# A change to a kernel

A Trainium2 kernel in raw Bass. Each change is traced through the code before it is run; then its result is given, and at the end why.

## The inputs

From the reference program:

~~~python
kernel_name = 'mk_cond_resid_d1_seqx_r2_c23976'
_drawn_inputs = setup_inputs
def setup_inputs(seed: int=0):
    np.random.seed(seed)
    _w = jnp.asarray
    def _rec_inputs():
        import jax
        import jax.numpy as jnp
        _rk = jax.random.key(seed)
        x = -0.0003929 + 0.9999 * jax.random.normal(jax.random.fold_in(_rk, 1), (8, 512, 512), jnp.float32)
        _lenS = 512 - jax.random.randint(jax.random.fold_in(_rk, 7), (8,), 0, max(1, 512 // 4) + 1, jnp.int32)
        _lenS2 = 512 - jax.random.randint(jax.random.fold_in(_rk, 8), (8,), 0, max(1, 512 // 4) + 1, jnp.int32)
        itok_B_0_2 = jax.random.randint(jax.random.fold_in(_rk, 11), (8,), 0, 3, jnp.int32)
        return (x, itok_B_0_2)
    x, itok_B_0_2 = _rec_inputs()
    def _L0_cond_setup():
        import jax, jax.numpy as jnp
        import numpy as np
        D_MODEL = 512
        D_FF = 2048
        N_EXPERTS = 5
        BATCH = 8
        SEQ = 1024
        def _gated_ffn(x, wi0, wi1, wo):
            g = jax.nn.gelu(x @ wi0, approximate=True)
            l = x @ wi1
            return g * l @ wo
        key = jax.random.key(seed)
        ks = jax.random.split(key, 12)
        s = 0.02
        inp = {'hidden_states': jax.random.normal(ks[0], (BATCH, SEQ, D_MODEL), jnp.float32), 'type_label': jax.random.randint(ks[1], (BATCH,), 0, N_EXPERTS, jnp.int32), 'Wi0': jax.random.normal(ks[2], (N_EXPERTS, D_MODEL, D_FF), jnp.float32) * s, 'Wi1': jax.random.normal(ks[3], (N_EXPERTS, D_MODEL, D_FF), jnp.float32) * s, 'Wo': jax.random.normal(ks[4], (N_EXPERTS, D_FF, D_MODEL), jnp.float32) * s, 'sWi0': jax.random.normal(ks[5], (D_MODEL, D_FF), jnp.float32) * s, 'sWi1': jax.random.normal(ks[6], (D_MODEL, D_FF), jnp.float32) * s, 'sWo': jax.random.normal(ks[7], (D_FF, D_MODEL), jnp.float32) * s, 'g0': jax.random.normal(ks[8], (2 * D_MODEL, D_MODEL), jnp.float32) * s, 'g1': jax.random.normal(ks[9], (D_MODEL, 2), jnp.float32) * s}
        return inp
    _L0_cond_all = _L0_cond_setup()
    _L0_cond_in = {k: v for k, v in _L0_cond_all.items() if k in ('Wi0', 'Wi1', 'Wo', 'sWi0', 'sWi1', 'sWo', 'g0', 'g1')}
    del _L0_cond_all
    return {'x': x, 'itok_B_0_2': itok_B_0_2, 'L0_cond_Wi0': _L0_cond_in['Wi0'], 'L0_cond_Wi1': _L0_cond_in['Wi1'], 'L0_cond_Wo': _L0_cond_in['Wo'], 'L0_cond_sWi0': _L0_cond_in['sWi0'], 'L0_cond_sWi1': _L0_cond_in['sWi1'], 'L0_cond_sWo': _L0_cond_in['sWo'], 'L0_cond_g0': _L0_cond_in['g0'], 'L0_cond_g1': _L0_cond_in['g1']}
def setup_inputs(seed=0):
    import zlib
    import numpy as np
    out = dict(_drawn_inputs(seed))
    spreads = {}
    factors = {'L0_cond_g0': 8.0, 'L0_cond_g1': 8.0}
    for name, (base, spread) in spreads.items():
        noise = np.random.default_rng([zlib.crc32(name.encode()), seed]).standard_normal(out[name].shape)
        drawn = base * np.exp(spread * noise) if base else spread * noise
        out[name] = jnp.asarray(drawn.astype(out[name].dtype))
    for name, factor in factors.items():
        out[name] = (out[name] * factor).astype(out[name].dtype)
    return out
~~~

## The kernel

This version passes the check below. Parts that the changes do not touch are left out, as marked.

~~~python
from contextlib import ExitStack
import concourse.bass as bass
from concourse import mybir
F32 = mybir.dt.float32
F32R = mybir.dt.float32r
I32 = mybir.dt.int32
ALU = mybir.AluOpType
ACT = mybir.ActivationFunctionType
AX = mybir.AxisListType
RADD = bass.bass_isa.ReduceOp.add
P = 128
HALF = 256
IDLE_MATMULS = 10
HI, LO = 0, 1
EXPERT, SHARED = 0, 1
GATE, LIN = 0, 1
P5, P1, P6, P2, P7, P3, P4 = range(7)
PRODUCTS = 7
GROUPS = [(0, 4), (4, 6), (6, 7)]
LAST_OF = (P2, P3, P4)
PASSES = [(LO, HI), (HI, LO), (HI, HI)]
STEPS = 8
PAIR_STEPS = 3 * STEPS
PAIR_TURNS = 4 * STEPS
WIDE0 = STEPS
EXPERT1 = 3 * STEPS
def first_turn(n):
    pair, q = divmod(n, PAIR_STEPS)
    return pair * PAIR_TURNS + (q if q < STEPS else 2 * q - STEPS if q < 2 * STEPS else q + STEPS)
# ... lines 30 to 41 left out
def downs(t):
    return 4 * t - (4 if WIDE0 <= t % PAIR_TURNS < EXPERT1 else 0)
def gelus(t):
    pair, q = divmod(t, PAIR_TURNS)
    wide = min(max(q - WIDE0, 0), 2 * STEPS)
    return 3 * (pair * PAIR_STEPS + q - wide + (wide + 1) // 2)
def products(t):
    pair, q = divmod(t, PAIR_TURNS)
    wide = min(max(q - WIDE0, 0), 2 * STEPS)
    return 3 * (pair * PAIR_STEPS + q - wide + wide // 2)
def a_splits(m, g):
    return 4 if m == 0 else m * 3 + (g + 2)
def x_splits(b, g):
    return 8 if b == 0 else b * 3 + (g + 6)
def build(nc, x_cols, x_rows, labels, experts, shared, g0_rows, g1_rows, out):
    BATCH, _, KC, TOK = x_cols.shape
    N_EXPERTS, CHUNKS, _, CHUNK_W = experts.shape
    D = KC * P
    MC = TOK // P
    WI = 2 * D
    NC = g0_rows.shape[1]
    PAIRS = BATCH // 2
    N_STEPS = PAIRS * PAIR_STEPS
    N_TURNS = PAIRS * PAIR_TURNS
    PAIR_ADDS = 2 * STEPS * MC
    assert CHUNK_W == WI + D and KC == 4 and MC == 4 and TOK == 2 * HALF and CHUNKS == 2 * STEPS and BATCH % 2 == 0
    with ExitStack() as ctx:
        def sb(name, shape, dt=F32):
            return ctx.enter_context(nc.sbuf_tensor(name, shape, dt))
        def sem(name):
            return ctx.enter_context(nc.semaphore(name))
# ... lines 73 to 82 left out
        s_out = sb("s_out", [P, 2, MC, D])
# ... lines 84 to 90 left out
        logits = sb("logits", [P, 2])
        logit_max = sb("logit_max", [P, 1])
        logit_diff = sb("logit_diff", [P, 2])
        exp_warm = sb("exp_warm", [P, 1])
# ... lines 95 to 97 left out
        gate_w = sb("gate_w", [P, 2])
# ... lines 99 to 102 left out
        last_rows = [x_src[:, MC:PRODUCTS, :, :].rearrange("p m k t -> p m (k t)"),
                     lin[:, 1:2, :, :].rearrange("p m f t -> p m (f t)")]
        LAST_ROWS = [(0, PRODUCTS - MC), (PRODUCTS - MC, MC)]
        last_hs = [t[:, 0:2, :, :, :].rearrange("p f a k t -> p f (a k t)") for t in a_op]
        e_out = x_src[:, 0:MC, :, :].rearrange("p m k t -> p m (k t)")
        def bank(name):
            return ctx.enter_context(nc.psum_tensor(name, [P, 512], F32))
        ps_pv = ctx.enter_context(nc.psum_tensor("ps_pv", [P, 2, 512], F32))
        ps_p5, ps_v = ps_pv[:, 0, :], ps_pv[:, 1, :]
        ps_c11 = bank("ps_c11")
        ps_c21 = bank("ps_c21")
        ps_out = [bank(f"ps_out{m}") for m in range(MC)]
# ... lines 115 to 122 left out
        gate_weights_loaded = sem("gate_weights_loaded")
        x_res_loaded = sem("x_res_loaded")
        last_rows_loaded = sem("last_rows_loaded")
# ... lines 126 to 130 left out
        a_ready = sem("a_ready")
# ... lines 132 to 134 left out
        wo_ready = sem("wo_ready")
        direct_done = sem("direct_done")
        p_done = [sem(f"p_done{i}") for i in range(PRODUCTS)]
# ... lines 138 to 140 left out
        u_copied = sem("u_copied")
# ... lines 142 to 144 left out
        product_done = sem("product_done")
        hid_hi_done = sem("hid_hi_done")
        hid_ready = sem("hid_ready")
        down_done = sem("down_done")
        added = sem("added")
        out_copied = sem("out_copied")
# ... lines 151 to 153 left out
        logits_part_done = sem("logits_part_done")
        logits_done = sem("logits_done")
        max_done = sem("max_done")
        logits_shifted = sem("logits_shifted")
        exp_done = sem("exp_done")
        weight_step = sem("weight_step")
        mixed = sem("mixed")
        last_down_done = sem("last_down_done")
        last_shared_mixed = sem("last_shared_mixed")
        last_mixed = sem("last_mixed")
        block = ctx.enter_context(nc.Block())
        def schedule(expert_pass, shared_pass):
            for pair in range(PAIRS):
                n0 = pair * PAIR_STEPS
                expert_pass(2 * pair, n0)
                shared_pass(2 * pair, n0 + STEPS)
                expert_pass(2 * pair + 1, n0 + 2 * STEPS)
        A_PLACE = {(0, 0): P1, (0, 1): P2, (1, 0): P7, (1, 1): P4}
        B_PLACE = {(0, 0): P1, (0, 1): P7, (1, 0): P2, (1, 1): P3}
# ... lines 173 to 283 left out
        def _(pe):
            def product(i, j, h, ps, start):
                for a in (GATE, LIN):
                    for k in range(2):
                        for q, (ap, xp) in enumerate(PASSES):
                            mm = nc.tensor.matmul(ps[:, a * HALF:(a + 1) * HALF], a_op[ap][:, i, a, k, :],
                                                  x_op[xp][:, j, k, h, :],
                                                  start=(start and a == 0 and k == 0 and q == 0),
                                                  stop=(a == 1 and k == 1 and q == 2), skip_group_check=True)
                return mm
            def wide_product(i, a, ps, start):
                for k in range(2):
                    for q, (ap, xp) in enumerate(PASSES):
                        mm = nc.tensor.matmul(ps, a_op[ap][:, i, a, k, :],
                                              x_op[xp][:, i, k, :, :].rearrange("p h t -> p (h t)"),
                                              start=(start and k == 0 and q == 0), stop=(k == 1 and q == 2),
                                              skip_group_check=True)
                return mm
            def down(m, s, start, stop, hidden):
                for f in range(2):
                    for q, (hp, wp) in enumerate(PASSES):
                        mm = nc.tensor.matmul(ps_out[m][:, :], hidden[hp][:, f, m * P:(m + 1) * P], wo[s][wp][:, f, :],
                                              start=(start and f == 0 and q == 0), stop=(stop and f == 1 and q == 2),
                                              skip_group_check=True)
                return mm
            hidden_of = [[t[:, h, :, :] for t in hs] for h in range(2)]
            def first_step():
                pe.wait_ge(a_ready, 1)
                pe.wait_ge(x_ready, 1)
                product(P1, P1, 0, ps_c11, True)
                pe.wait_ge(a_ready, 2)
                pe.wait_ge(x_ready, 2)
                product(P2, P2, 0, ps_c11, False).then_inc(direct_done, 1)
                pe.wait_ge(x_ready, 3)
                product(P1, P7, 0, ps_p5, True)
                pe.wait_ge(x_ready, 4)
                product(P2, P3, 0, ps_p5, False).then_inc(direct_done, 1)
                pe.wait_ge(a_ready, 3)
                product(P7, P1, 0, ps_c21, True)
                pe.wait_ge(a_ready, 4)
                product(P4, P2, 0, ps_c21, False).then_inc(direct_done, 1)
                product(P7, P7, 0, ps_v, True)
                product(P4, P3, 0, ps_v, False).then_inc(direct_done, 1)
            def c11_taken(t):
                if is_gate(t):
                    pe.wait_ge(gelu_done, gelus(t) + 1)
                else:
                    pe.wait_ge(product_done, products(t) + 1)
            def expert_tile(m, b, n):
                c = n % STEPS
                if c == 0 and b % 2 == 1:
                    pe.wait_ge(added, (b // 2 + 1) * PAIR_ADDS - MC + (m + 1))
                elif c == 0 and b > 0:
                    pe.wait_ge(out_copied, (b - 1) * MC + (m + 1))
                down(m, n % 2, c == 0, c == STEPS - 1, hidden_of[0]).then_inc(down_done, 1)
            def shared_tile(m, h, b, n):
                row = n % STEPS * 2 + h
                if row == 0:
                    pe.wait_ge(out_copied, b * MC + (m + 1))
                else:
                    pe.wait_ge(added, b // 2 * PAIR_ADDS + row * MC - MC + (m + 1))
                down(m, n % 2, True, True, hidden_of[h]).then_inc(down_done, 1)
            def expert_step(n, c, b):
                t = first_turn(n)
                h = b % 2
                def operands(i):
                    if i in (P1, P7, P4):
                        pe.wait_ge(a_ready, a_splits(n, (P1, P7, P4).index(i)))
                    if n > 1 and c == 0 and i == P1:
                        pe.wait_ge(x_ready, x_splits(b, 2))
                    if n == 1 and i in (P5, P6, P7, P4):
                        pe.wait_ge(x_ready, {P5: 5, P6: 6, P7: 7, P4: 8}[i])
                operands(P1)
                c11_taken(t - 1)
                product(P1, P1, h, ps_c11, True).then_inc(p_done[P1], 1)
                operands(P5)
                if n == 1:
                    pe.wait_ge(product_done, 2)
                else:
                    pe.wait_ge(c12_done, t - 1)
                product(P5, P5, h, ps_p5, True).then_inc(p_done[P5], 1)
                operands(P6)
                pe.wait_ge(p1_copied, t)
                product(P6, P6, h, ps_v, False).then_inc(p_done[P6], 1)
                product(P2, P2, h, ps_c11, False).then_inc(p_done[P2], 1)
                operands(P7)
                pe.wait_ge(v_copied, t)
                product(P7, P7, h, ps_v, False).then_inc(p_done[P7], 1)
                very_last = n == N_STEPS - 1
                if not very_last:
                    product(P3, P3, h, ps_p5, False).then_inc(p_done[P3], 1)
                pe.wait_ge(hid_ready, n)
                pe.wait_ge(wo_ready, n)
                if c == 0 and h == 1:
                    for hb in range(2):
                        for m in range(MC):
                            shared_tile(m, hb, b - 1, n - 1)
                else:
                    of = b - 1 if c == 0 else b
                    for m in range(2 if very_last else MC):
                        expert_tile(m, of, n - 1)
                operands(P4)
                pe.wait_ge(u_copied, t)
                product(P4, P4, h, ps_c21, False).then_inc(p_done[P4], 1)
                if very_last:
                    product(P3, P3, h, ps_p5, False).then_inc(p_done[P3], 1)
            def shared_turn(n, c, b, a):
                t = first_turn(n) + a
                if a == GATE:
                    pe.wait_ge(a_ready, a_splits(n, 0))
                    if c == 0:
                        pe.wait_ge(x_ready, x_splits(b + 1, 2))
                c11_taken(t - 1)
                wide_product(P1, a, ps_c11[:, :], True).then_inc(p_done[P1], 1)
                pe.wait_ge(c12_done, t - 1)
                wide_product(P5, a, ps_p5, True).then_inc(p_done[P5], 1)
                pe.wait_ge(p1_copied, t)
                wide_product(P6, a, ps_v, False).then_inc(p_done[P6], 1)
                wide_product(P2, a, ps_c11[:, :], False).then_inc(p_done[P2], 1)
                if a == GATE:
                    pe.wait_ge(a_ready, a_splits(n, 1))
                pe.wait_ge(v_copied, t)
                wide_product(P7, a, ps_v, False).then_inc(p_done[P7], 1)
                wide_product(P3, a, ps_p5, False).then_inc(p_done[P3], 1)
                if a == (GATE if c > 0 else LIN):
                    pe.wait_ge(hid_ready, n)
                    pe.wait_ge(wo_ready, n)
                for m in range(MC):
                    if c > 0:
                        shared_tile(m, a, b, n - 1)
                    elif a == LIN:
                        expert_tile(m, b, n - 1)
                if a == GATE:
                    pe.wait_ge(a_ready, a_splits(n, 2))
                pe.wait_ge(u_copied, t)
                wide_product(P4, a, ps_c21[:, :], False).then_inc(p_done[P4], 1)
            def expert_pass(b, n0):
                for c in range(1 if b == 0 else 0, STEPS):
# ... lines 422 to 425 left out
                    shared_turn(n0 + c, c, b, LIN)
            pe.wait_ge(idle_ready, 1)
            for i in range(IDLE_MATMULS):
                nc.tensor.matmul(ps_out[0][:, :], idle[:, 0:P], idle[:, :], start=True, stop=True)
            first_step()
            schedule(expert_pass, shared_pass)
            pe.wait_ge(wo_ready, N_STEPS)
            pe.wait_ge(hid_ready, N_STEPS)
            for m in range(2):
                down(m, 1, False, True, last_hs).then_inc(last_down_done, 1)
            for m in range(2, MC):
                expert_tile(m, BATCH - 1, N_STEPS - 2)
            pe.wait_ge(hid_ready, N_STEPS + 1)
            for m in range(2, MC):
                down(m, 1, False, True, last_hs).then_inc(last_down_done, 1)
        @block.scalar
        def _(sc):
            def a_hi(m, g):
                if m == 1:
                    sc.wait_ge(direct_done, 2 if g == 0 else 4)
                else:
                    sc.wait_ge(p_done[LAST_OF[g]], last_turn(m - 1))
                sc.wait_ge(sums_done, m * 3 - (1 if g == 0 else 0))
                i, j = GROUPS[g]
                nc.scalar.copy(a_op[HI][:, i:j, :, :, :], a_src[m % 2][:, i:j, :, :, :]).then_inc(a_hi_done, 1)
            def x_hi(b, g, t):
                if t > 0:
                    sc.wait_ge(p_done[P4], t)
                sc.wait_ge(x_sums_done, b * 4 + (3 if g == 0 else 4))
                i, j = GROUPS[g]
                nc.scalar.copy(x_op[HI][:, i:j, :, b % 2, :], x_src[:, i:j, :, :]).then_inc(x_hi_done, 1)
            def first_a_hi(i):
                sc.wait_ge(first_a[i], 16)
                nc.scalar.copy(a_op[HI][:, i, :, :, :], a_src[0][:, i, :, :, :]).then_inc(a_hi_done, 1)
            def first_x_hi(i):
                if i in first_b:
                    sc.wait_ge(first_b[i], 16)
                nc.scalar.copy(x_op[HI][:, i, :, 0, :], x_src[:, i, :, :]).then_inc(x_hi_done, 1)
            def wo_hi(n):
                sc.wait_ge(wo_loaded, n * 32 + 32)
                if n > 1:
                    sc.wait_ge(down_done, downs(down_turn(n - 2)))
                nc.scalar.copy(wo[n % 2][HI][:, :, :], raw_wo[:, :, :]).then_inc(wo_hi_done, 1)
            def hid_hi(n):
                sc.wait_ge(product_done, products(last_turn(n) + 1))
                if n > 0:
                    sc.wait_ge(down_done, downs(down_turn(n - 1)))
                if is_wide(n):
                    nc.scalar.copy(hs[HI][:, :, :, :], act[:, :, :, :]).then_inc(hid_hi_done, 1)
                else:
                    nc.scalar.copy(hs[HI][:, 0, :, :], act[:, LIN, :, :]).then_inc(hid_hi_done, 1)
            def last_hid_hi(t0, t1):
                sc.wait_ge(product_done, products(N_TURNS) - (1 if t0 == 0 else 0))
                sc.wait_ge(p_done[P5], N_TURNS - 1)
                nc.scalar.copy(last_hs[HI][:, :, t0:t1], act[:, LIN, :, t0:t1]).then_inc(hid_hi_done, 1)
            def gelu(to, of):
                nc.scalar.activation(to, of, ACT.Gelu_apprx_tanh).then_inc(gelu_done, 1)
            def c21_gelu(t):
                if is_lin(t):
                    return
                if t > 0:
                    sc.wait_ge(p_done[P4], t)
                if is_gate(t):
                    gelu(act[:, :, 1, 0:HALF], halves(ps_c21[:, :]))
                else:
                    gelu(act[:, GATE, 1, 0:HALF], ps_c21[:, 0:HALF])
            def c21_taken(t):
                if is_gate(t):
                    sc.wait_ge(gelu_done, gelus(t) + 3)
                else:
                    sc.wait_ge(product_done, products(t) + 3)
            def copy_out(m, b, t):
                sc.wait_ge(down_done, downs(t) - MC + (m + 1))
                nc.scalar.copy(e_out[:, m, :], ps_out[m][:, :]).then_inc(out_copied, 1)
            def copies_out(b, t):
                sc.wait_ge(x_ready, x_splits(b + 1, 2))
                for m in range(MC):
                    copy_out(m, b, t)
            def first_step():
                for i in (P1, P2):
                    first_x_hi(i)
                    first_a_hi(i)
                for i in (P7, P3):
                    first_x_hi(i)
                for i in (P7, P4):
                    first_a_hi(i)
                sc.wait_ge(direct_done, 1)
                gelu(act[:, GATE, 0, 0:HALF], ps_c11[:, 0:HALF])
                for i, done in ((P5, 1), (P6, 2)):
                    sc.wait_ge(x_sums_done, done)
                    first_x_hi(i)
                a_hi(1, 0)
                sc.wait_ge(direct_done, 4)
                gelu(act[:, GATE, :, HALF:TOK], ps_pv[:, :, 0:HALF])
# ... lines 520 to 530 left out
            def copy_v(t):
                sc.wait_ge(p_done[P6], t)
                sc.wait_ge(p5_saved, t)
                nc.scalar.copy(ps_p5, ps_v).then_inc(v_copied, 1)
            def copy_u(t):
                sc.wait_ge(p_done[P7], t)
                c21_taken(t - 1)
                nc.scalar.copy(ps_c21[:, :], ps_v).then_inc(u_copied, 1)
            def expert_step(n, c, b):
                t = first_turn(n)
# ... lines 541 to 545 left out
                if n == 1:
                    sc.wait_ge(x_sums_done, 4)
                    nc.scalar.copy(x_op[HI][:, P7, :, 0, :], x_src[:, P7, :, :]).then_inc(x_hi_done, 1)
                else:
                    hid_hi(n - 1)
                save_p5(t)
                if n == 1:
                    a_hi(1, 1)
                copy_v(t)
                if n == 1:
                    hid_hi(0)
                    wo_hi(0)
                a_hi(n, 2)
                if n == 1:
                    first_x_hi(P4)
                if new_x and c == STEPS - 1:
                    x_hi(b + 1, 1, t0)
                    x_hi(b + 1, 2, t0)
                sc.wait_ge(p_done[P2], t)
                if is_wide(n - 1):
                    sc.wait_ge(hid_ready, n)
                gelu(act[:, GATE, 0, 0:HALF], ps_c11[:, 0:HALF])
                copy_u(t)
                if not very_last:
                    a_hi(n + 1, 0)
                else:
                    wo_hi(n)
                    c21_gelu(t)
                    last_hid_hi(0, HALF)
                sc.wait_ge(c22_done, t)
                sc.wait_ge(c12_done, t)
                gelu(act[:, GATE, :, HALF:TOK], act[:, GATE, :, HALF:TOK])
                if new_x and c == STEPS - 2:
                    x_hi(b + 1, 0, t0)
                if not very_last:
# ... lines 581 to 602 left out
            def shared_lin(n, c, b):
                t = last_turn(n)
                c21_gelu(t - 1)
                copy_p1(t)
                save_p5(t)
                copy_v(t)
                copy_u(t)
                a_hi(n + 1, 0)
                a_hi(n + 1, 1)
                if c == 0:
                    copies_out(b, t)
            def exponentials(b):
                sc.wait_ge(logits_shifted, b + 1)
                nc.scalar.activation(gate_exp[:, :], logit_diff[:, :], ACT.Exp, accum_out=gate_den[:, :]
                                     ).then_inc(exp_done, 1)
# ... lines 618 to 620 left out
            def shared_pass(b, n0):
                for c in range(STEPS):
                    shared_gate(n0 + c, c, b)
                    shared_lin(n0 + c, c, b)
            first_step()
            schedule(expert_pass, shared_pass)
            sc.wait_ge(last_down_done, 1)
            nc.scalar.copy(e_out[0:1, 0, :], ps_out[0][0:1, :]).then_inc(out_copied, 1)
            last_hid_hi(HALF, TOK)
            nc.scalar.activation(exp_warm[:, :], act[:, LIN, 0, 0:1], ACT.Exp)
            exponentials(BATCH - 1)
        @block.vector
        def _(dve):
            def lo(to, of, hi, done):
                nc.vector.tensor_tensor(to, of, hi.bitcast(F32), ALU.subtract).then_inc(done, 1)
            def weight_sums(m, i):
                s = m % 2
                def at(i):
                    return a_src[s][:, i, :, :, :].rearrange("p a k f -> p (a k f)")
                def pair(i, j):
                    return a_src[s][:, i:j + 1:j - i, :, :, :].rearrange("p q a k f -> p q (a k f)")
                if i == 0:
                    dve.wait_ge(w_loaded[s], (m + 1) // 2 * 64)
                    nc.vector.tensor_tensor(at(P5), at(P7), at(P4), ALU.add).then_inc(sums_done, 1)
                elif i == 1:
                    dve.wait_ge(sums_done, m * 3 - 2)
                    nc.vector.tensor_tensor(pair(P6, P7), pair(P5, P1), pair(P1, P7), ALU.subtract
                                            ).then_inc(sums_done, 1)
                else:
                    dve.wait_ge(sums_done, m * 3 - 1)
                    nc.vector.tensor_tensor(at(P3), at(P2), at(P6), ALU.subtract).then_inc(sums_done, 1)
# ... lines 652 to 666 left out
            def difference(i, one, other):
                nc.vector.tensor_tensor(x_src[:, i, :, :], x_src[:, one, :, :], x_src[:, other, :, :], ALU.subtract
                                        ).then_inc(x_sums_done, 1)
            def wo_lo(n):
                dve.wait_ge(wo_hi_done, n + 1)
                lo(wo[n % 2][LO][:, :, :], raw_wo[:, :, :], wo[n % 2][HI][:, :, :], wo_ready)
            def hid_lo(n):
                dve.wait_ge(hid_hi_done, n + 1)
                if is_wide(n):
                    lo(hs[LO][:, :, :, :], act[:, :, :, :], hs[HI][:, :, :, :], hid_ready)
                else:
                    lo(hs[LO][:, 0, :, :], act[:, LIN, :, :], hs[HI][:, 0, :, :], hid_ready)
            def last_hid_lo(t0, t1, count):
                dve.wait_ge(hid_hi_done, count)
                lo(last_hs[LO][:, :, t0:t1], act[:, LIN, :, t0:t1], last_hs[HI][:, :, t0:t1], hid_ready)
            def c11_product(t):
# ... lines 683 to 687 left out
                else:
                    dve.wait_ge(gelu_done, gelus(t) + 1)
                    nc.vector.tensor_tensor(act[:, LIN, 0, 0:HALF], act[:, GATE, 0, 0:HALF], ps_c11[:, HALF:2 * HALF],
                                            ALU.mult).then_inc(product_done, 1)
            def c21_product(t):
                if is_gate(t):
                    return
                if is_lin(t):
                    dve.wait_ge(gelu_done, gelus(t))
                    dve.wait_ge(p_done[P4], t)
                    nc.vector.tensor_tensor(act[:, :, 1, 0:HALF], act[:, :, 1, 0:HALF], halves(ps_c21[:, :]), ALU.mult
                                            ).then_inc(product_done, 1)
                else:
                    dve.wait_ge(gelu_done, gelus(t) + 3)
                    nc.vector.tensor_tensor(act[:, LIN, 1, 0:HALF], act[:, GATE, 1, 0:HALF], ps_c21[:, HALF:2 * HALF],
                                            ALU.mult).then_inc(product_done, 1)
            def last_c21_product():
                t = N_TURNS - 1
                dve.wait_ge(gelu_done, gelus(t) + 2)
                nc.vector.tensor_tensor(act[:, LIN, 1, 0:HALF], act[:, GATE, 1, 0:HALF], ps_c21[:, HALF:2 * HALF], ALU.mult
                                        ).then_inc(product_done, 1)
            def c22(t, to):
                dve.wait_ge(u_copied, t)
                dve.wait_ge(p5_saved, t)
                nc.vector.tensor_tensor(to, halves(ps_v), p5[:, :, :], ALU.add).then_inc(c22_done, 1)
            def c12(t, to):
                dve.wait_ge(p_done[P3], t)
                nc.vector.tensor_tensor(to, halves(ps_p5), p5[:, :, :], ALU.add).then_inc(c12_done, 1)
            def add_tile(m, h, b, n, t, skip):
                dve.wait_ge(down_done, downs(t) - skip - MC + (m + 1))
                to = s_out[:, h, m, :]
                if n % STEPS == 0:
                    if b > 0:
                        dve.wait_ge(out_stored, (b - 2 + h) * 16 + 16)
                    nc.vector.tensor_copy(to, ps_out[m][:, :]).then_inc(added, 1)
                else:
                    dve.wait_ge(added, b // 2 * PAIR_ADDS + (n % STEPS * 2 + h - 2) * MC + (m + 1))
                    nc.vector.tensor_tensor(to, to, ps_out[m][:, :], ALU.add).then_inc(added, 1)
            def first_step():
                for n, i in enumerate((P1, P2)):
                    first_x_lo(i, n + 1)
                    first_a_lo(i, n + 1)
                for n, i in enumerate((P7, P3)):
                    first_x_lo(i, n + 3)
                for n, i in enumerate((P7, P4)):
                    first_a_lo(i, n + 3)
                difference(P5, P7, P1)
                dve.wait_ge(x_sums_done, 1)
                difference(P6, P3, P5)
                for i in range(3):
                    weight_sums(1, i)
                c11_product(0)
                a_lo(1, 0)
                first_x_lo(P5, 5)
                first_x_lo(P6, 6)
                dve.wait_ge(gelu_done, 2)
                nc.vector.tensor_tensor(act[:, LIN, :, HALF:TOK], act[:, GATE, :, HALF:TOK], ps_pv[:, :, HALF:2 * HALF],
                                        ALU.mult).then_inc(product_done, 1)
                dve.wait_ge(x_sums_done, 2)
                difference(P4, P2, P6)
                difference(P7, P3, P7)
                first_x_lo(P7, 7)
                a_lo(1, 1)
            def expert_step(n, c, b):
# ... lines 752 to 756 left out
                if n == 1:
                    hid_lo(0)
                    wo_lo(0)
                if not very_last:
                    weight_sums(n + 1, 0)
                    weight_sums(n + 1, 1)
                if n > 1:
                    hid_lo(n - 1)
                if not very_last:
                    weight_sums(n + 1, 2)
                a_lo(n, 2)
                if n == 1:
                    first_x_lo(P4, 8)
                between(b, c)
                dve.wait_ge(hid_ready, n)
                c11_product(t)
                c22(t, act[:, :, 1, HALF:TOK])
                if very_last:
                    wo_lo(n)
                    last_c21_product()
                    last_hid_lo(0, HALF, N_STEPS)
                c12(t, act[:, :, 0, HALF:TOK])
                if after_shared:
                    add_tile(0, 0, b - 1, n - 1, t, MC)
                if not very_last:
                    a_lo(n + 1, 0)
                if after_shared:
                    for m in range(1, MC):
                        add_tile(m, 0, b - 1, n - 1, t, MC)
                dve.wait_ge(gelu_done, gelus(t) + (3 if very_last else 2))
                nc.vector.tensor_tensor(act[:, LIN, :, HALF:TOK], act[:, LIN, :, HALF:TOK], act[:, GATE, :, HALF:TOK],
                                        ALU.mult).then_inc(product_done, 1)
                if new_x and c == STEPS - 2:
                    x_lo(b + 1, 0)
# ... lines 791 to 830 left out
            def shared_lin(n, c, b):
                t = last_turn(n)
                c11_product(t)
                dve.wait_ge(product_done, products(t) + 1)
                c22(t, lin[:, :, 1, :])
                c12(t, lin[:, :, 0, :])
                dve.wait_ge(c22_done, t)
                dve.wait_ge(c12_done, t)
                dve.wait_ge(gelu_done, gelus(t - 1) + 2)
                nc.vector.tensor_tensor(act[:, :, :, HALF:TOK], act[:, :, :, HALF:TOK], lin[:, :, :, :], ALU.mult
                                        ).then_inc(product_done, 1)
                a_lo(n + 1, 0)
                if c > 0:
                    for m in range(MC):
                        add_tile(m, 1, b, n - 1, t, 0)
                a_lo(n + 1, 1)
            def gate_half(b, i):
                dve.wait_ge(gate_weights_loaded, (b * 2 + i + 2) * 16)
                dve.wait_ge(row_spread, b * 2 + (i + 1))
                for c in range(NC):
                    gate_sums(b, i, c)
            def gate_sums(b, i, c):
                if i or c:
                    dve.wait_ge(gate_prod_done, b * (2 * NC) + (i * NC + c))
                nc.vector.tensor_tensor_reduce(gate_prod, g0_sb[:, c, :], gate_row[:, i, :],
                                               1.0, gate_sum[:, 0, c:c + 1] if i else 0.0, ALU.mult, ALU.add,
                                               gate_sum[:, i, c:c + 1]).then_inc(gate_prod_done, 1)
            def gate_logits(b):
                dve.wait_ge(gate_prod_done, b * (2 * NC) + 2 * NC)
                nc.vector.tensor_scalar(gate_act[:, :], gate_sum[:, 1, :], 0.0, None, ALU.max).then_inc(gate_act_done, 1)
                dve.wait_ge(gate_act_done, b + 1)
                for c in range(2):
                    nc.vector.tensor_tensor_reduce(logit_prod[:, c, :], g1_sb[:, c, :], gate_act[:, :], 1.0, 0.0,
                                                   ALU.mult, ALU.add, logit_part[:, c:c + 1]
                                                   ).then_inc(logits_part_done, 1)
            def shift_logits(b):
                dve.wait_ge(logits_done, b + 1)
                nc.vector.tensor_reduce(logit_max[:, :], logits[:, :], AX.X, ALU.max).then_inc(max_done, 1)
                dve.wait_ge(max_done, b + 1)
                nc.vector.tensor_scalar(logit_diff[:, :], logits[:, :], logit_max[:, 0:1], None, ALU.subtract
                                        ).then_inc(logits_shifted, 1)
            def gate_weights(b):
                dve.wait_ge(exp_done, b + 1)
                nc.vector.reciprocal(gate_inv[:, :], gate_den[:, :]).then_inc(weight_step, 1)
                dve.wait_ge(weight_step, b * 2 + 1)
                nc.vector.tensor_scalar(gate_w[:, :], gate_exp[:, :], gate_inv[:, 0:1], None, ALU.mult
                                        ).then_inc(weight_step, 1)
            def combine_shared(b):
                dve.wait_ge(weight_step, b * 2 + 2)
                dve.wait_ge(x_res_loaded, b * 16 + 16)
                dve.wait_ge(added, (b // 2 + 1) * PAIR_ADDS)
                to = s_out[:, b % 2, :, :]
                nc.vector.scalar_tensor_tensor(to, to, gate_w[:, SHARED:SHARED + 1], x_res[:, :, :], ALU.mult, ALU.add
                                               ).then_inc(mixed, 1)
            def combine_last_shared():
                dve.wait_ge(weight_step, BATCH * 2)
                dve.wait_ge(last_rows_loaded, 32)
                to = s_out[:, 1, 0:MC - 1, :]
                nc.vector.scalar_tensor_tensor(to, to, gate_w[:, SHARED:SHARED + 1], last_rows[0], ALU.mult, ALU.add
                                               ).then_inc(mixed, 1)
            def combine_expert(b):
                dve.wait_ge(mixed, b * 2 + 1)
                dve.wait_ge(out_copied, (b + 1) * MC)
                nc.vector.scalar_tensor_tensor(s_out[:, b % 2, :, :], e_out[:, :, :], gate_w[:, EXPERT:EXPERT + 1],
                                               s_out[:, b % 2, :, :], ALU.mult, ALU.add).then_inc(mixed, 1)
            def expert_pass(b, n0):
                for c in range(1 if b == 0 else 0, STEPS):
                    expert_step(n0 + c, c, b)
            def shared_pass(b, n0):
                for c in range(STEPS):
                    shared_gate(n0 + c, c, b)
                    shared_lin(n0 + c, c, b)
            nc.vector.memset(idle[:, :], 0.0).then_inc(idle_ready, 1)
            first_step()
            schedule(expert_pass, shared_pass)
            last_hid_lo(HALF, TOK, N_STEPS + 1)
            dve.wait_ge(gate_weights_loaded, BATCH * 32 + 16)
            dve.wait_ge(row_spread, BATCH * 2)
            for c in range(NC):
                gate_sums(BATCH - 1, 1, c)
            gate_logits(BATCH - 1)
            shift_logits(BATCH - 1)
            gate_weights(BATCH - 1)
            combine_last_shared()
            dve.wait_ge(mixed, BATCH * 2 - 1)
            for m in range(MC):
                dve.wait_ge(last_down_done, m + 1)
                if m == MC - 1:
                    dve.wait_ge(last_shared_mixed, 2)
                nc.vector.scalar_tensor_tensor(s_out[:, 1, m, :], ps_out[m][:, :], gate_w[:, EXPERT:EXPERT + 1],
                                               s_out[:, 1, m, :], ALU.mult, ALU.add).then_inc(last_mixed, 1)
        @block.gpsimd
        def _(pool):
            def difference(i, one, other):
                nc.gpsimd.tensor_tensor(x_src[:, i, :, :], x_src[:, one, :, :], x_src[:, other, :, :], ALU.subtract
                                        ).then_inc(x_sums_done, 1)
            def moving_sums(b):
                pool.wait_ge(x_loaded, b * 64)
                difference(P5, P7, P1)
                pool.wait_ge(x_sums_done, b * 4 + 1)
                difference(P7, P3, P7)
                difference(P6, P3, P5)
                pool.wait_ge(x_sums_done, b * 4 + 3)
                difference(P4, P2, P6)
            def spread_shared(b):
                pool.wait_ge(added, (b // 2 + 1) * PAIR_ADDS - 2 * MC + b % 2 * MC + 1)
                nc.gpsimd.partition_broadcast(gate_row[:, 0, :], s_out[0:1, b % 2, 0, :]).then_inc(row_spread, 1)
            def spread_expert(b):
                pool.wait_ge(out_copied, b * MC + 1)
                nc.gpsimd.partition_broadcast(gate_row[:, 1, :], e_out[0:1, 0, :]).then_inc(row_spread, 1)
            def sum_logits(b):
                pool.wait_ge(logits_part_done, b * 2 + 2)
                nc.gpsimd.partition_all_reduce(logits[:, :], logit_part[:, :], P, RADD).then_inc(logits_done, 1)
            for b in range(BATCH):
                if b > 0:
                    spread_shared(b - 1)
                    spread_expert(b - 1)
                    sum_logits(b - 1)
                if b + 1 < BATCH:
                    moving_sums(b + 1)
            spread_shared(BATCH - 1)
            spread_expert(BATCH - 1)
            sum_logits(BATCH - 1)
            pool.wait_ge(weight_step, BATCH * 2)
            pool.wait_ge(last_rows_loaded, 32)
            to = s_out[:, 1, MC - 1, :]
            nc.gpsimd.tensor_scalar(to, to, gate_w[:, SHARED:SHARED + 1], None, ALU.mult).then_inc(last_shared_mixed, 1)
            pool.wait_ge(last_shared_mixed, 1)
            nc.gpsimd.tensor_tensor(to, to, last_rows[1][:, 0, :], ALU.add).then_inc(last_shared_mixed, 1)
def kernel(x, itok_B_0_2, L0_cond_Wi0, L0_cond_Wi1, L0_cond_Wo, L0_cond_sWi0, L0_cond_sWi1, L0_cond_sWo,
           L0_cond_g0, L0_cond_g1):
    import numpy as np
    import concourse.bacc as bacc
    from concourse import mybir as mb
    from concourse.bass_utils import run_bass_kernel_spmd
    x, labels = np.asarray(x), np.asarray(itok_B_0_2)
    BATCH, TOK, D = x.shape
    E, _, F = L0_cond_Wi0.shape
    KC, MC, CHUNKS, NC = D // P, TOK // P, F // P, D // P
    def chunked(wi0, wi1, wo):
        n = wi0.shape[0]
        ups = [np.asarray(w).reshape(n, KC, P, CHUNKS, P).transpose(0, 3, 2, 1, 4).reshape(n, CHUNKS, P, D)
               for w in (wi0, wi1)]
        return np.ascontiguousarray(np.concatenate(ups + [np.asarray(wo).reshape(n, CHUNKS, P, D)], axis=-1))
    by_row = x.reshape(BATCH, P, MC, D)
    arrays = {
        "x_cols": by_row.reshape(BATCH, P, MC, KC, P).transpose(0, 4, 3, 2, 1).reshape(BATCH, P, KC, TOK),
        "x_rows": by_row,
        "labels": labels.reshape(1, BATCH),
        "experts": chunked(L0_cond_Wi0, L0_cond_Wi1, L0_cond_Wo),
        "shared": chunked(*(np.asarray(w)[None] for w in (L0_cond_sWi0, L0_cond_sWi1, L0_cond_sWo)))[0],
        "g0_rows": np.asarray(L0_cond_g0).reshape(2, D, NC, P).transpose(3, 2, 0, 1),
        "g1_rows": np.asarray(L0_cond_g1).reshape(NC, P, 2).transpose(1, 2, 0),
    }
    arrays = {name: np.ascontiguousarray(a) for name, a in arrays.items()}
    nc = bacc.Bacc("TRN2", target_bir_lowering=False, num_devices=1)
    args = [nc.dram_tensor(name, a.shape, mb.dt.from_np(a.dtype), kind="ExternalInput").ap()
            for name, a in arrays.items()]
    out = nc.dram_tensor("out", by_row.shape, mb.dt.from_np(x.dtype), kind="ExternalOutput").ap()
    build(nc, *args, out)
    results = run_bass_kernel_spmd(nc, [arrays], core_ids=[0])
    return results.results[0]["out"].reshape(x.shape)
~~~

## The check

Each version is built for the chip and then run in the instruction-level simulator with its race detector on. The run must end, and the outputs must be finite and agree with the reference within bounds. A version can fail by a data race, a semaphore race, a deadlock, NaN or inf, wrong values, a read of memory that it has not written, or a refusal by the build. The simulator fills memory that was never written with NaN and refuses most reads of bytes that still belong to an earlier tile.

## Change 1, to the kernel above

~~~diff
--- before.py
+++ after.py
@@ -159,8 +159,9 @@
         weight_step = sem("weight_step")
         mixed = sem("mixed")
         last_down_done = sem("last_down_done")
-        last_shared_mixed = sem("last_shared_mixed")
         last_mixed = sem("last_mixed")
+        negative_copied = sem("negative_copied")
+        rows_added = sem("rows_added")
         block = ctx.enter_context(nc.Block())
         def schedule(expert_pass, shared_pass):
             for pair in range(PAIRS):
@@ -299,8 +300,8 @@
                                               start=(start and k == 0 and q == 0), stop=(k == 1 and q == 2),
                                               skip_group_check=True)
                 return mm
-            def down(m, s, start, stop, hidden):
-                for f in range(2):
+            def down(m, s, start, stop, hidden, fs=range(2)):
+                for f in fs:
                     for q, (hp, wp) in enumerate(PASSES):
                         mm = nc.tensor.matmul(ps_out[m][:, :], hidden[hp][:, f, m * P:(m + 1) * P], wo[s][wp][:, f, :],
                                               start=(start and f == 0 and q == 0), stop=(stop and f == 1 and q == 2),
@@ -331,11 +332,15 @@
                     pe.wait_ge(product_done, products(t) + 1)
             def expert_tile(m, b, n):
                 c = n % STEPS
-                if c == 0 and b % 2 == 1:
+                start = c == 0
+                if c == 0 and b == BATCH - 1:
+                    pe.wait_ge(negative_copied, m + 1)
+                    start = False
+                elif c == 0 and b % 2 == 1:
                     pe.wait_ge(added, (b // 2 + 1) * PAIR_ADDS - MC + (m + 1))
                 elif c == 0 and b > 0:
                     pe.wait_ge(out_copied, (b - 1) * MC + (m + 1))
-                down(m, n % 2, c == 0, c == STEPS - 1, hidden_of[0]).then_inc(down_done, 1)
+                down(m, n % 2, start, c == STEPS - 1, hidden_of[0]).then_inc(down_done, 1)
             def shared_tile(m, h, b, n):
                 row = n % STEPS * 2 + h
                 if row == 0:
@@ -369,9 +374,9 @@
                 operands(P7)
                 pe.wait_ge(v_copied, t)
                 product(P7, P7, h, ps_v, False).then_inc(p_done[P7], 1)
-                very_last = n == N_STEPS - 1
-                if not very_last:
-                    product(P3, P3, h, ps_p5, False).then_inc(p_done[P3], 1)
+                if n == N_STEPS - 1:
+                    return
+                product(P3, P3, h, ps_p5, False).then_inc(p_done[P3], 1)
                 pe.wait_ge(hid_ready, n)
                 pe.wait_ge(wo_ready, n)
                 if c == 0 and h == 1:
@@ -380,13 +385,11 @@
                             shared_tile(m, hb, b - 1, n - 1)
                 else:
                     of = b - 1 if c == 0 else b
-                    for m in range(2 if very_last else MC):
+                    for m in range(MC):
                         expert_tile(m, of, n - 1)
                 operands(P4)
                 pe.wait_ge(u_copied, t)
                 product(P4, P4, h, ps_c21, False).then_inc(p_done[P4], 1)
-                if very_last:
-                    product(P3, P3, h, ps_p5, False).then_inc(p_done[P3], 1)
             def shared_turn(n, c, b, a):
                 t = first_turn(n) + a
                 if a == GATE:
@@ -429,13 +432,24 @@
                 nc.tensor.matmul(ps_out[0][:, :], idle[:, 0:P], idle[:, :], start=True, stop=True)
             first_step()
             schedule(expert_pass, shared_pass)
+            n, t, b = N_STEPS - 1, N_TURNS - 1, BATCH - 1
+            pe.wait_ge(hid_ready, n)
+            pe.wait_ge(wo_ready, n)
+            expert_tile(0, b, n - 1)
+            pe.wait_ge(a_ready, a_splits(n, 2))
+            pe.wait_ge(u_copied, t)
+            product(P4, P4, 1, ps_c21, False).then_inc(p_done[P4], 1)
+            product(P3, P3, 1, ps_p5, False).then_inc(p_done[P3], 1)
+            down(1, 0, False, False, hidden_of[0], [0])
             pe.wait_ge(wo_ready, N_STEPS)
             pe.wait_ge(hid_ready, N_STEPS)
-            for m in range(2):
-                down(m, 1, False, True, last_hs).then_inc(last_down_done, 1)
+            down(0, 1, False, True, last_hs).then_inc(last_down_done, 1)
+            down(1, 0, False, False, hidden_of[0], [1])
+            pe.wait_ge(hid_ready, N_STEPS + 1)
+            down(1, 1, False, True, last_hs).then_inc(last_down_done, 1)
             for m in range(2, MC):
-                expert_tile(m, BATCH - 1, N_STEPS - 2)
-            pe.wait_ge(hid_ready, N_STEPS + 1)
+                expert_tile(m, b, n - 1)
+            pe.wait_ge(hid_ready, N_STEPS + 2)
             for m in range(2, MC):
                 down(m, 1, False, True, last_hs).then_inc(last_down_done, 1)
         @block.scalar
@@ -475,7 +489,7 @@
                 else:
                     nc.scalar.copy(hs[HI][:, 0, :, :], act[:, LIN, :, :]).then_inc(hid_hi_done, 1)
             def last_hid_hi(t0, t1):
-                sc.wait_ge(product_done, products(N_TURNS) - (1 if t0 == 0 else 0))
+                sc.wait_ge(product_done, products(N_TURNS) - (1 if t1 <= HALF else 0))
                 sc.wait_ge(p_done[P5], N_TURNS - 1)
                 nc.scalar.copy(last_hs[HI][:, :, t0:t1], act[:, LIN, :, t0:t1]).then_inc(hid_hi_done, 1)
             def gelu(to, of):
@@ -497,6 +511,9 @@
             def copy_out(m, b, t):
                 sc.wait_ge(down_done, downs(t) - MC + (m + 1))
                 nc.scalar.copy(e_out[:, m, :], ps_out[m][:, :]).then_inc(out_copied, 1)
+            def negative(m):
+                sc.wait_ge(added, PAIRS * PAIR_ADDS - MC + (m + 1))
+                nc.scalar.activation(ps_out[m][:, :], s_out[:, 1, m, :], ACT.Copy, scale=-1.0).then_inc(negative_copied, 1)
             def copies_out(b, t):
                 sc.wait_ge(x_ready, x_splits(b + 1, 2))
                 for m in range(MC):
@@ -552,6 +569,9 @@
                 if n == 1:
                     a_hi(1, 1)
                 copy_v(t)
+                if b == BATCH - 1 and c == 1:
+                    for m in range(MC):
+                        negative(m)
                 if n == 1:
                     hid_hi(0)
                     wo_hi(0)
@@ -571,7 +591,8 @@
                 else:
                     wo_hi(n)
                     c21_gelu(t)
-                    last_hid_hi(0, HALF)
+                    last_hid_hi(0, P)
+                    last_hid_hi(P, HALF)
                 sc.wait_ge(c22_done, t)
                 sc.wait_ge(c12_done, t)
                 gelu(act[:, GATE, :, HALF:TOK], act[:, GATE, :, HALF:TOK])
@@ -624,10 +645,8 @@
                     shared_lin(n0 + c, c, b)
             first_step()
             schedule(expert_pass, shared_pass)
-            sc.wait_ge(last_down_done, 1)
-            nc.scalar.copy(e_out[0:1, 0, :], ps_out[0][0:1, :]).then_inc(out_copied, 1)
             last_hid_hi(HALF, TOK)
-            nc.scalar.activation(exp_warm[:, :], act[:, LIN, 0, 0:1], ACT.Exp)
+            nc.scalar.activation(exp_warm[:, :], logits[:, 0:1], ACT.Exp)
             exponentials(BATCH - 1)
         @block.vector
         def _(dve):
@@ -706,6 +725,15 @@
                 dve.wait_ge(gelu_done, gelus(t) + 2)
                 nc.vector.tensor_tensor(act[:, LIN, 1, 0:HALF], act[:, GATE, 1, 0:HALF], ps_c21[:, HALF:2 * HALF], ALU.mult
                                         ).then_inc(product_done, 1)
+            def rows_and_shared():
+                dve.wait_ge(last_rows_loaded, 32)
+                dve.wait_ge(added, PAIRS * PAIR_ADDS)
+                for rows, (m0, m1) in zip(last_rows, LAST_ROWS):
+                    nc.vector.tensor_tensor(rows, rows, s_out[:, 1, m0:m1, :], ALU.add).then_inc(rows_added, 1)
+            def last_row():
+                dve.wait_ge(last_down_done, 1)
+                nc.vector.tensor_tensor(e_out[0:1, 0, :], ps_out[0][0:1, :], s_out[0:1, 1, 0, :], ALU.add
+                                        ).then_inc(out_copied, 1)
             def c22(t, to):
                 dve.wait_ge(u_copied, t)
                 dve.wait_ge(p5_saved, t)
@@ -760,6 +788,8 @@
                 if not very_last:
                     weight_sums(n + 1, 0)
                     weight_sums(n + 1, 1)
+                if very_last:
+                    rows_and_shared()
                 if n > 1:
                     hid_lo(n - 1)
                 if not very_last:
@@ -774,8 +804,11 @@
                 if very_last:
                     wo_lo(n)
                     last_c21_product()
-                    last_hid_lo(0, HALF, N_STEPS)
+                    last_hid_lo(0, P, N_STEPS)
                 c12(t, act[:, :, 0, HALF:TOK])
+                if very_last:
+                    last_hid_lo(P, HALF, N_STEPS + 1)
+                    last_row()
                 if after_shared:
                     add_tile(0, 0, b - 1, n - 1, t, MC)
                 if not very_last:
@@ -848,8 +881,8 @@
                 dve.wait_ge(gate_weights_loaded, (b * 2 + i + 2) * 16)
                 dve.wait_ge(row_spread, b * 2 + (i + 1))
                 for c in range(NC):
-                    gate_sums(b, i, c)
-            def gate_sums(b, i, c):
+                    gate_sum_of(b, i, c)
+            def gate_sum_of(b, i, c):
                 if i or c:
                     dve.wait_ge(gate_prod_done, b * (2 * NC) + (i * NC + c))
                 nc.vector.tensor_tensor_reduce(gate_prod, g0_sb[:, c, :], gate_row[:, i, :],
@@ -882,12 +915,6 @@
                 to = s_out[:, b % 2, :, :]
                 nc.vector.scalar_tensor_tensor(to, to, gate_w[:, SHARED:SHARED + 1], x_res[:, :, :], ALU.mult, ALU.add
                                                ).then_inc(mixed, 1)
-            def combine_last_shared():
-                dve.wait_ge(weight_step, BATCH * 2)
-                dve.wait_ge(last_rows_loaded, 32)
-                to = s_out[:, 1, 0:MC - 1, :]
-                nc.vector.scalar_tensor_tensor(to, to, gate_w[:, SHARED:SHARED + 1], last_rows[0], ALU.mult, ALU.add
-                                               ).then_inc(mixed, 1)
             def combine_expert(b):
                 dve.wait_ge(mixed, b * 2 + 1)
                 dve.wait_ge(out_copied, (b + 1) * MC)
@@ -903,22 +930,24 @@
             nc.vector.memset(idle[:, :], 0.0).then_inc(idle_ready, 1)
             first_step()
             schedule(expert_pass, shared_pass)
-            last_hid_lo(HALF, TOK, N_STEPS + 1)
-            dve.wait_ge(gate_weights_loaded, BATCH * 32 + 16)
+            last = BATCH - 1
+            dve.wait_ge(gate_weights_loaded, last * 32 + 48)
             dve.wait_ge(row_spread, BATCH * 2)
-            for c in range(NC):
-                gate_sums(BATCH - 1, 1, c)
-            gate_logits(BATCH - 1)
-            shift_logits(BATCH - 1)
-            gate_weights(BATCH - 1)
-            combine_last_shared()
-            dve.wait_ge(mixed, BATCH * 2 - 1)
+            for c in range(2):
+                gate_sum_of(last, 1, c)
+            last_hid_lo(HALF, TOK, N_STEPS + 2)
+            for c in range(2, NC):
+                gate_sum_of(last, 1, c)
+            gate_logits(last)
+            shift_logits(last)
+            gate_weights(last)
+            dve.wait_ge(weight_step, BATCH * 2)
+            dve.wait_ge(rows_added, 2)
+            tiles = [last_rows[0][:, m, :] for m in range(PRODUCTS - MC)] + [last_rows[1][:, 0, :]]
             for m in range(MC):
                 dve.wait_ge(last_down_done, m + 1)
-                if m == MC - 1:
-                    dve.wait_ge(last_shared_mixed, 2)
-                nc.vector.scalar_tensor_tensor(s_out[:, 1, m, :], ps_out[m][:, :], gate_w[:, EXPERT:EXPERT + 1],
-                                               s_out[:, 1, m, :], ALU.mult, ALU.add).then_inc(last_mixed, 1)
+                nc.vector.scalar_tensor_tensor(s_out[:, 1, m, :], ps_out[m][:, :], gate_w[:, EXPERT:EXPERT + 1], tiles[m],
+                                               ALU.mult, ALU.add).then_inc(last_mixed, 1)
         @block.gpsimd
         def _(pool):
             def difference(i, one, other):
@@ -951,12 +980,6 @@
             spread_shared(BATCH - 1)
             spread_expert(BATCH - 1)
             sum_logits(BATCH - 1)
-            pool.wait_ge(weight_step, BATCH * 2)
-            pool.wait_ge(last_rows_loaded, 32)
-            to = s_out[:, 1, MC - 1, :]
-            nc.gpsimd.tensor_scalar(to, to, gate_w[:, SHARED:SHARED + 1], None, ALU.mult).then_inc(last_shared_mixed, 1)
-            pool.wait_ge(last_shared_mixed, 1)
-            nc.gpsimd.tensor_tensor(to, to, last_rows[1][:, 0, :], ALU.add).then_inc(last_shared_mixed, 1)
 def kernel(x, itok_B_0_2, L0_cond_Wi0, L0_cond_Wi1, L0_cond_Wo, L0_cond_sWi0, L0_cond_sWi1, L0_cond_sWo,
            L0_cond_g0, L0_cond_g1):
     import numpy as np
~~~

### Trace

1. The diff, in order.
- Semaphores: `last_shared_mixed` goes; `negative_copied` and `rows_added` come.
- PE: `down` takes `fs`. `expert_tile` for the last batch at c=0 waits `negative_copied` and uses start=False on `ps_out[m]`. The very last `expert_step` returns after P7, and its remainder moves to the tail, with tile 1 split by f.
- Scalar: `last_hid_hi` condition `t1 <= HALF`; `negative(m)` writes `ps_out[m]` from `s_out[:, 1, m]` at b=7, c=1; first-half hidden split in two; the `e_out` copy removed; `exp_warm` now reads `logits[:, 0:1]`.
- Vector: `rows_and_shared` (`last_rows`, `s_out`), `last_row` (`e_out`, `ps_out[0]`, `out_copied`), split `last_hid_lo`, `gate_sum_of` rename, new tail and final mix; `combine_last_shared` removed.
- Pool: last shared scaling removed.

2. Algebra. The two gate weights are `gate_exp` times the reciprocal of its sum, so they add to 1. The old result w_e·E + w_s·S + x equals w_e·(E − S) + (S + x). `negative` puts −S in PSUM, the matmuls add E, `rows_and_shared` builds x + S, and the final op multiplies by the EXPERT weight and adds `tiles[m]`. Tiles 0..2 are `last_rows[0]`, tile 3 is `last_rows[1]`, matching `LAST_ROWS` (0,3),(3,4). `last_row` computes (E − S) + S in row 0 for the gate, which is E. Values agree apart from rounding.

3. Do start=False matmuls add onto −S? The previous writers of `ps_out[m]` are shared tiles with `down(..., True, True, ...)`, covering 512 columns and 128 partitions. Their bits stay set; the Trainium skill's PSUM page says ScalarE writes neither set nor clear `has_written`, and stop has no observable effect. Accumulation onto the seed follows. The write is fp32, legal for ScalarE. The same page's warning about nonzero seeds concerns clear bits; here they are set.

4. Bank ordering for the seed. `negative(m)` waits `added` at 4·64 − 4 + m+1, i.e. 253..256; the add that read `ps_out[m]` has finished. PE's first last-batch tile waits `negative_copied` m+1. No bank overlap there.

5. Could that wait deadlock? Scalar sits in `negative` before `a_hi(n, 2)`, so the h=1 adds must precede `a_lo(n, 2)` on DVE. The printed code adds h=0 in the c=0 step; the h=1 adds lie in left-out lines (`between` or the end of `expert_step`). The printed lines do not settle it, and nothing printed shows a cycle.

6. PE tail with N_STEPS=96, n=95, t=127, b=7. `expert_tile(0, 7, 94)`: c=6, slot 0. Tile 1 uses `down(1, 0, ...)` with fs [0], later [1], slot 0 again, start and stop False. Then slot 1 for `last_hs`. Each f is done once. `down_done` loses tile 1's increment; the last printed waits, in `hid_hi(94)` and `wo_hi(95)`, concern step 93, so they do not need it.

7. Hidden counts. `hid_lo` 0..94 gives `hid_ready` 95; the three last parts give 96, 97, 98. PE waits 96 for tile 0 (tokens 0:128), 97 for tile 1, 98 for tiles 2 and 3. `hid_hi_done` waits are 96, 97, 98 likewise. Both first-half copies wait for `products(N_TURNS) - 1`, met by `last_c21_product`. All match.

8. Does the end cycle? Scalar `copy_u(127)` needs P7, already issued; PE's P4 needs `u_copied`; `c21_gelu` needs P4; `last_c21_product` follows; P3 follows P4 and feeds `c12`. `last_row` waits `last_down_done` 1, which needs `wo_ready` 96 and `hid_ready` 96, both issued by DVE before it. No cycle.

9. Does `rows_and_shared` stall? It waits `last_rows_loaded` 32, raised by the left-out `load_last_rows`; where that is queued is not printed. `added` 256 was already needed by the c=1 seed. Its two outputs are separate and cover `x_src` 4..6 and `lin[:, 1]`, with no printed later user but the final mix, guarded by `rows_added` 2.

10. `out_copied` now comes from two engines. Scalar reaches 28 for batches 0..6, and DVE's `combine_expert(6)` waits 28 before `last_row` makes 29. Pool waits 29. The increments are ordered.

11. Overwrites of `s_out[:, 1, m]` by the final mix. Scalar's seed reads are ordered via `negative_copied`, PE and `last_down_done`; Pool's `spread_shared(7)` read via `row_spread` 16; DVE's own reads via `rows_added` and `out_copied` to Pool's `row_spread`. Closed.

12. `exp_warm` moved its source: `nc.scalar.activation(exp_warm[:, :], logits[:, 0:1], ACT.Exp)`. Who writes `logits`? Pool's `sum_logits(b)`, with `partition_all_reduce(logits[:, :], ...)`. Batch 6's write is ordered before the read if the left-out call of `exponentials(6)` preceded it, since it waits on `logits_shifted`. Batch 7's write is the question: what makes it wait until this read has ended?

13. Pool waits `logits_part_done` 16, raised by DVE's `gate_logits(7)`. Before it DVE waits `hid_hi_done` 98, raised by `last_hid_hi(HALF, TOK)`, the Scalar instruction just in front of the warm-up. That increment says the copy is complete, not the activation behind it. The warm-up carries no `then_inc`. The other waits on the path, `row_spread`, `gate_weights_loaded`, `gate_prod_done` and `gate_act_done`, concern Pool, DMA and DVE. Scalar's own next wait, `logits_shifted` 8, orders Scalar after Pool, the wrong way for this pair.

14. So the Scalar read of `logits[:, 0:1]` and Pool's batch-7 write of the same bytes are unordered. The overview says engines run independently and synchronize only through semaphores. In time, several DVE operations lie between, so the value is probably untouched, and `exp_warm` is discarded; yet a detector that goes by semaphores sees a read and write with no edge. The old source, `act[:, LIN, 0, 0:1]`, has no printed later writer, so it was safe.

15. Weighing. Seed, algebra, counts and the tail hold. The left-out placement of the h=1 adds and the last-rows load leaves a small deadlock risk. The unordered `logits` read against Pool's last all-reduce is present on every schedule. The forecast is a data race.

Verdict before the run: it fails with a data race (chance of passing: 21 in 100).

### Result

The version failed with a data race.

~~~text
RaceCondition: Single-core race (core 0)
WRITE(logits) without proper synchronization with prior op READ(logits) which is Activation instruction #1348, but this WRITE is only synchronized with Activation instructions through #1347.
Prior Instruction I-19135 : ACT Activation out=[dt.float32@exp_warm_set:[[1, 128], [1, 1]]] in=[dt.float32@logits_set:[[2, 128], [1, 1]], 0, 1, 0] func=ActivationFunctionType.Exp 
Current Instruction I-23386 :  PL PartitionAllReduce wait:S[logits_part_done]>=16 out=[dt.float32@logits_set:[[2, 128], [1, 2]]] in=[dt.float32@logit_part_set:[[2, 128], [1, 2]]] isa_opcode=240 verify=True op_name=PartitionAllReduce _channels=128 _reduce_op=ReduceOp.add  update:S[logits_done]++1
~~~

## Trying a fix

Steps 12 to 14 found it: READ(logits), Activation #1348, is the warm-up `exp_warm` from `logits[:, 0:1]`; Pool's WRITE after `logits_part_done` 16 is ordered only through #1347. The read needs a source without a later writer, as `act[:, LIN, 0, 0:1]` was.

~~~diff
--- before.py
+++ after.py
@@ -647,5 +647,5 @@
             schedule(expert_pass, shared_pass)
             last_hid_hi(HALF, TOK)
-            nc.scalar.activation(exp_warm[:, :], logits[:, 0:1], ACT.Exp)
+            nc.scalar.activation(exp_warm[:, :], act[:, LIN, 0, 0:1], ACT.Exp)
             exponentials(BATCH - 1)
         @block.vector
~~~

The warm-up no longer touches `logits`, and no printed instruction writes its new source later. That source was produced before the `product_done` count for which `last_hid_hi` waits, so the read is ordered too. No semaphore count or tile changes. The seed, tail and counter rules appear sound; the remaining risk is a second fault in left-out lines or in the final mix that the race stopped the run from reaching. Chance of passing: 88 in 100.

The patched version passed the check.

The run confirms that with `act[:, LIN, 0, 0:1]` as the source the race is gone and no second one appears; the patched version was not run on a chip. The patch cures the fault by removing the conflicting access. It gives up one line of the change, `logits` as the warm-up's source, and the rest stays. Keeping that source would need Pool's write ordered after the read. An increment on the warm-up and a Pool wait for it before `sum_logits(BATCH - 1)` would do that. So, by the printed waits, would issuing the warm-up before `last_hid_hi(HALF, TOK)`, whose increment Pool's chain already follows. Neither was run.

## Why change 1 failed

The deciding rule is the message's: a write must be synchronized with the prior read of the same bytes. The Trainium skill's overview page supports it, saying that engines run in parallel and synchronize only through semaphores. Before the change the warm-up did not touch `logits`, so Pool's write had no Scalar read to wait for.

Only the checker objects, by the printed code: the read cannot disturb Pool's write, and no printed line reads `exp_warm`. Chip: not run.

The trace in hindsight. The forecast was right, and steps 12 to 14 decided it. The patched version keeps the −S seed, the tail order and the last-rows load, so the deadlock doubts of steps 5 and 9 are settled for the check, as are the sums of step 2. Steps 5, 9 and 12 rested in part on left-out lines. Step 3's reliance on set bits passes in the simulator; that pass settles nothing about a chip.

To carry over. When an instruction is given a new source, even one whose result is discarded, check the next writer of that source: if it is on another engine, its wait chain must start from an increment on the read itself or on something ordered after it, not on the instruction just before it.
